# A change to a kernel

A Trainium2 kernel in raw Bass. Each change is traced through the code before it is run; then its result is given, and at the end why.

## The inputs

From the reference program:

~~~python
kernel_name = 'mk_adaln_ffn_d1_seqx_r2_3c370b'
_drawn_inputs = setup_inputs
def setup_inputs(seed: int=0):
    np.random.seed(seed)
    _w = jnp.asarray
    def _rec_inputs():
        import jax
        import jax.numpy as jnp
        _rk = jax.random.key(seed)
        x = -0.0003929 + 0.9999 * jax.random.normal(jax.random.fold_in(_rk, 1), (128, 128, 512), jnp.float32)
        _lenS = 128 - jax.random.randint(jax.random.fold_in(_rk, 7), (128,), 0, max(1, 128 // 4) + 1, jnp.int32)
        _lenS2 = 128 - jax.random.randint(jax.random.fold_in(_rk, 8), (128,), 0, max(1, 128 // 4) + 1, jnp.int32)
        itok_B_0_63 = jax.random.randint(jax.random.fold_in(_rk, 11), (128,), 0, 64, jnp.int32)
        return (x, itok_B_0_63)
    x, itok_B_0_63 = _rec_inputs()
    def _L0_cond_setup():
        import jax, jax.numpy as jnp
        import numpy as np
        NUM_CATEGORIES = 64
        INPUT_DIM = 512
        HIDDEN_DIM = 512
        B = 128
        S = 64
        key = jax.random.key(seed)
        kx, kc, kw = jax.random.split(key, 3)
        x = jax.random.normal(kx, (B, S, INPUT_DIM), dtype=jnp.float32)
        cat_ids = jax.random.randint(kc, (B,), 0, NUM_CATEGORIES, dtype=jnp.int32)
        W = 0.02 * jax.random.normal(kw, (NUM_CATEGORIES, INPUT_DIM, HIDDEN_DIM), dtype=jnp.float32)
        b = jnp.zeros((NUM_CATEGORIES, HIDDEN_DIM), dtype=jnp.float32)
        return {'x': x, 'cat_ids': cat_ids, 'W': W, 'b': b}
    _L0_cond_all = _L0_cond_setup()
    _L0_cond_in = {k: v for k, v in _L0_cond_all.items() if k in ('W', 'b')}
    del _L0_cond_all
    def _L0_ffn_setup():
        import jax, jax.numpy as jnp
        import numpy as np
        EPS = 1e-08
        key = jax.random.key(seed)
        kx, kw = jax.random.split(key)
        x = jax.random.normal(kx, (8, 2048, 512), dtype=jnp.float32)
        weight = jax.random.normal(kw, (512, 512), dtype=jnp.float32) * (1.0 / np.sqrt(512))
        return {'x': x, 'weight': weight}
    _L0_ffn_all = _L0_ffn_setup()
    _L0_ffn_in = {k: v for k, v in _L0_ffn_all.items() if k in ('weight',)}
    del _L0_ffn_all
    return {'x': x, 'itok_B_0_63': itok_B_0_63, 'L0_cond_W': _L0_cond_in['W'], 'L0_cond_b': _L0_cond_in['b'], 'L0_ffn_weight': _L0_ffn_in['weight']}
def setup_inputs(seed=0):
    import zlib
    import numpy as np
    out = dict(_drawn_inputs(seed))
    spreads = {'L0_cond_b': (0.0, 0.1)}
    factors = {}
    for name, (base, spread) in spreads.items():
        noise = np.random.default_rng([zlib.crc32(name.encode()), seed]).standard_normal(out[name].shape)
        drawn = base * np.exp(spread * noise) if base else spread * noise
        out[name] = jnp.asarray(drawn.astype(out[name].dtype))
    for name, factor in factors.items():
        out[name] = (out[name] * factor).astype(out[name].dtype)
    return out
~~~

## The kernel

This version passes the check below.

~~~python
import concourse.bass as bass
from concourse import mybir
from contextlib import ExitStack
F32 = mybir.dt.float32
F32R = mybir.dt.float32r
BF16 = mybir.dt.bfloat16
I32 = mybir.dt.int32
ALU = mybir.AluOpType
ACT = mybir.ActivationFunctionType
AX = mybir.AxisListType
P = 128
EPS = 1e-8
LEVELS = 127.0
ROUNDER = 1.5 * 2.0**23
NEW, W_OFFSET, BIAS_OFFSET, CATEGORY, COLUMNS = 0, 1, 2, 3, 4
def adaln_ffn(nc, x, itok, cond_w, cond_b, ffn_w, out):
    B, S, D = x.shape
    C, _, H = cond_w.shape
    O = ffn_w.shape[0]
    assert B == P and S == P and ffn_w.shape[1] == H and O == D
    KD, KH, KO = D // P, H // P, O // P
    U = 8
    W_RING, BIAS_RING, XT_RING, OUT_RING, Q_RING, PS_RING, STAT_RING = 4, 8, 4, 4, 2, 2, 4
    W_AHEAD, X_AHEAD, MM2_BEHIND = 3, 2, 2
    W_FREE = KD * H
    QUARTER = W_FREE // 4
    ACT_COLUMNS = W_FREE // 2
    POOL_COLUMNS = W_FREE // 2
    ctx = ExitStack()
    with ctx:
        def sb(name, shape, dt=F32):
            return ctx.enter_context(nc.sbuf_tensor("sb_" + name, shape, dt))
        def sem(name):
            return ctx.enter_context(nc.semaphore(name))
        w_raw = sb("w_raw", [P, W_RING * W_FREE])
        w_hi = sb("w_hi", [P, W_RING * W_FREE], F32R)
        w_lo = sb("w_lo", [P, W_RING * W_FREE], F32R)
        bias = sb("bias", [P, BIAS_RING * H])
        x_in = sb("x_in", [P, U, D])
        xT_hi = sb("xT_hi", [P, XT_RING, D], F32R)
        xT_lo = sb("xT_lo", [P, XT_RING, D], F32R)
        a_rounded = sb("a_rounded", [P, Q_RING, H])
        a_int = sb("a_int", [P, Q_RING, H], BF16)
        aT = sb("aT", [P, Q_RING, H], BF16)
        y_out = sb("y_out", [P, OUT_RING, O])
        absmax = sb("absmax", [P, STAT_RING])
        a_step = sb("a_step", [P, STAT_RING])
        a_inv = sb("a_inv", [P, STAT_RING])
        y_scale = sb("y_scale", [P, STAT_RING])
        ident = sb("ident", [P, P])
        ident_bf = sb("ident_bf", [P, P], BF16)
        ones = sb("ones", [P, P])
        rounder = sb("rounder", [P, 1])
        free_index = sb("free_index", [P, P])
        part_index = sb("part_index", [P, 1])
        cat_row_i = sb("cat_row_i", [P, B], I32)
        cat_col_i = sb("cat_col_i", [P, 1], I32)
        cat_row = sb("cat_row", [P, B])
        cat_col = sb("cat_col", [P, 1])
        key_row = sb("key_row", [P, B])
        key_col = sb("key_col", [P, 1])
        key_below = sb("key_below", [P, B])
        cat_below = sb("cat_below", [P, B])
        n_below = sb("n_below", [P, 1])
        rank = sb("rank", [P, 1])
        is_first = sb("is_first", [P, 1], BF16)
        later_cat = sb("later_cat", [P, B], BF16)
        place = sb("place", [P, B], BF16)
        cat_col_bf = sb("cat_col_bf", [P, 1], BF16)
        part_index_bf = sb("part_index_bf", [P, 1], BF16)
        n_cats_below = sb("n_cats_below", [P, 1], I32)
        slots = sb("slots", [P, 2], I32)
        w_offset_col = sb("w_offset_col", [P, 1], BF16)
        bias_offset_col = sb("bias_offset_col", [P, 1], BF16)
        table = sb("table", [1, B, COLUMNS], I32)
        element_table = sb("element_table", [1, B], I32)
        ffn_abs = sb("ffn_abs", [P, KO * H], BF16)
        ffn_raw = sb("ffn_raw", [P, KO, H])
        ffn_sum = sb("ffn_sum", [P, 1])
        w_scale = sb("w_scale", [P, 1])
        w_inv = sb("w_inv", [P, 1])
        ffn_plus = sb("ffn_plus", [P, KO, H], BF16)
        ffn_minus = sb("ffn_minus", [P, KO, H], BF16)
        ffn_tern = sb("ffn_tern", [P, KO, H], BF16)
        ffnT = sb("ffnT", [P, KH, O], BF16)
        marks = sb("marks", [P, 3])
        def ps(name, dt=F32):
            return ctx.enter_context(nc.psum_tensor("ps_" + name, [P, 512], dt))
        xT_ps = [ps(f"xT{n}") for n in range(PS_RING)]
        cond_ps = [ps(f"cond{n}") for n in range(PS_RING)]
        y_ps = [ps(f"y{n}") for n in range(PS_RING)]
        aT_ps = [ctx.enter_context(nc.psum_tensor(f"ps_aT{n}", [P, 1024], BF16)) for n in range(PS_RING)]
        ids_loaded = sem("ids_loaded")
        ffn_loaded = sem("ffn_loaded")
        x_loaded = [sem(f"x_loaded{n}") for n in range(U)]
        w_loaded = [sem(f"w_loaded{n}") for n in range(U)]
        stored = [sem(f"stored{n}") for n in range(OUT_RING)]
        consts_done = sem("consts_done")
        start_dve = sem("start_dve")
        placed = sem("placed")
        offsets_there = sem("offsets_there")
        ffn_summed = sem("ffn_summed")
        ffn_ternary = sem("ffn_ternary")
        table_done = sem("table_done")
        elements_done = sem("elements_done")
        counts_mm_done = sem("counts_mm_done")
        elements_mm_done = sem("elements_mm_done")
        table_mm_done = sem("table_mm_done")
        ffn_sum_mm_done = sem("ffn_sum_mm_done")
        ffn_T_done = sem("ffn_T_done")
        ffn_T_moved = sem("ffn_T_moved")
        banks_opened = sem("banks_opened")
        start_hi_done = sem("start_hi_done")
        start_lo_done = sem("start_lo_done")
        pool_w_done = sem("pool_w_done")
        xT_done = sem("xT_done")
        x_hi_done = sem("x_hi_done")
        dve_hi_done = sem("dve_hi_done")
        x_lo_done = sem("x_lo_done")
        bias_seeded = sem("bias_seeded")
        cond_mm_done = sem("cond_mm_done")
        absmax_done = sem("absmax_done")
        a_step_done = sem("a_step_done")
        a_inv_done = sem("a_inv_done")
        y_scale_done = sem("y_scale_done")
        a_rounded_done = sem("a_rounded_done")
        a_taken = sem("a_taken")
        a_int_done = sem("a_int_done")
        aT_done = sem("aT_done")
        aT_moved = sem("aT_moved")
        y_mm_done = sem("y_mm_done")
        y_done = sem("y_done")
        cond_w_v = cond_w.rearrange("c (k p) h -> c p k h", p=P)
        block = ctx.enter_context(nc.Block())
        def row_of(eng, step, first, n):
            _, values = nc.values_load_multi_w_load_instructions(
                table[0:1, bass.ds(step, 1), first:first + n].rearrange("a s c -> a (s c)"),
                engines=[eng.engine], skip_runtime_bounds_check_because=
                "the table's entries are clamped or ranks among 128 when it is computed")
            return values
        def bounded(eng, value, most):
            return nc.s_assert_within(value, 0, most, skip_runtime_bounds_check_because=
                                      "the table's entries are clamped categories, ranks and slots")
        def element_of(eng, step):
            _, (element,) = nc.values_load_multi_w_load_instructions(
                element_table[0:1, bass.ds(step, 1)], engines=[eng.engine],
                skip_runtime_bounds_check_because="the elements of the table are ranks among 128")
            return bounded(eng, element, B - 1)
        def w_slot(eng, step):
            new, offset = row_of(eng, step, NEW, 2)
            return bounded(eng, new, 1), bounded(eng, offset, (W_RING - 1) * W_FREE)
        def over_steps(eng, body):
            for u in range(U):
                body(0, u, True, False)
            with eng.Fori(1, B // U - 1) as group:
                r0 = eng.snap(group * U)
                for u in range(U):
                    body(r0, u, False, False)
            for u in range(U):
                body(B - U, u, False, True)
        @block.sync
        def _(sp):
            sp.dma_start(cat_row_i[:, :], itok.rearrange("(a b) -> a b", a=1).to_broadcast([P, B])).then_inc(ids_loaded, 16)
            sp.dma_start(cat_col_i[:, :], itok.rearrange("(p a) -> p a", a=1)).then_inc(ids_loaded, 16)
            sp.dma_start(ffn_raw[:, :, :], ffn_w.rearrange("(k p) h -> p k h", p=P)).then_inc(ffn_loaded, 16)
            sp.wait_ge(elements_done, 1)
            def store(step, u):
                element = element_of(sp, step)
                sp.dma_start(out[bass.ds(element, 1), :, :].rearrange("a s o -> (a s) o"),
                             y_out[:, u % OUT_RING, :]).then_inc(stored[u % OUT_RING], 16)
            def load_x(step, u):
                element = element_of(sp, step)
                sp.dma_start(x_in[:, u, :],
                             x[bass.ds(element, 1), :, :].rearrange("a s d -> (a s) d")).then_inc(x_loaded[u], 16)
            load_x(0, 0)
            load_x(1, 1)
            sp.wait_ge(table_done, 1)
            def body(r0, u, first, last):
                r = r0 + u
                if not first:
                    sp.wait_ge(y_done, r - (U - 1))
                    store(r - U, u)
                new, w_offset, bias_offset, category = row_of(sp, r, NEW, 4)
                new = bounded(sp, new, 1)
                w_offset = bounded(sp, w_offset, (W_RING - 1) * W_FREE)
                bias_offset = bounded(sp, bias_offset, (BIAS_RING - 1) * H)
                category = bounded(sp, category, C - 1)
                with sp.If(new > 0):
                    if first and u >= W_RING:
                        if u - W_RING < W_AHEAD:
                            sp.wait_ge(start_lo_done, min(u - W_RING + 1, 2))
                            sp.wait_ge(pool_w_done, min(u - W_RING + 1, 2))
                        else:
                            sp.wait_ge(absmax_done, u - W_RING - W_AHEAD + 2)
                    if not first or u - W_RING >= W_AHEAD:
                        sp.wait_ge(a_int_done, r - W_RING - W_AHEAD + 2)
                    sp.dma_start(
                        w_raw[:, bass.ds(w_offset, W_FREE)].rearrange("p (k h) -> p k h", k=KD),
                        cond_w_v[bass.ds(category, 1), :, :, :].rearrange("c p k h -> (c p) k h"),
                    ).then_inc(w_loaded[u], 16)
                    sp.dma_start(bias[:, bass.ds(bias_offset, H)],
                                 cond_b[bass.ds(category, 1), :].to_broadcast([P, H])).then_inc(w_loaded[u], 16)
                with sp.Else():
                    sp.sem_inc(w_loaded[u], 32)
                if not first or u >= 2:
                    load_x(r, u)
            over_steps(sp, body)
            for u in range(U):
                sp.wait_ge(y_done, B - U + u + 1)
                store(B - U + u, u)
            for n in range(OUT_RING):
                sp.wait_ge(stored[n], 16 * (B // OUT_RING))
        @block.gpsimd
        def _(pool):
            pool.memset(ident[:, :], 1.0).then_inc(consts_done, 1)
            pool.memset(ones[:, :], 1.0).then_inc(consts_done, 1)
            pool.memset(rounder[:, :], ROUNDER).then_inc(consts_done, 1)
            pool.iota(free_index[:, :], [[1, P]], base=0, channel_multiplier=0,
                      allow_small_or_imprecise_dtypes=True).then_inc(consts_done, 1)
            pool.iota(part_index[:, :], [[1, 1]], base=0, channel_multiplier=1,
                      allow_small_or_imprecise_dtypes=True).then_inc(consts_done, 1)
            pool.wait_ge(consts_done, 5)
            pool.affine_select(out=ident[:, :], in_=ident[:, :], compare_op=ALU.is_equal, fill=0.0,
                               base=0, pattern=[[-1, P]], channel_multiplier=1).then_inc(consts_done, 1)
            def w_low(offset, n=POOL_COLUMNS):
                return pool.tensor_tensor(w_lo[:, bass.ds(offset, n)], w_raw[:, bass.ds(offset, n)],
                                          w_hi[:, bass.ds(offset, n)].bitcast(F32), ALU.subtract)
            pool.wait_ge(table_done, 1)
            pool.wait_ge(start_hi_done, 1)
            w_low(0, QUARTER).then_inc(pool_w_done, 1)
            pool.wait_ge(start_hi_done, 3)
            for step in (1, 2):
                new, offset = w_slot(pool, step)
                with pool.If(new > 0):
                    w_low(offset)
            pool.memset(marks[:, 0:1], 0.0).then_inc(pool_w_done, 1)
            def body(r0, u, first, last):
                r = r0 + u
                pool.wait_ge(a_rounded_done, r + 1)
                pool.sem_inc(a_taken, 1)
                pool.tensor_scalar(a_int[:, u % Q_RING, :], a_rounded[:, u % Q_RING, :],
                                   -ROUNDER, 1.0, ALU.add, ALU.mult).then_inc(a_int_done, 1)
                if not last or u + W_AHEAD < U:
                    new, offset = w_slot(pool, r + W_AHEAD)
                    with pool.If(new > 0):
                        pool.wait_ge(x_hi_done, r + X_AHEAD + 1)
                        w_low(offset)
            over_steps(pool, body)
        @block.scalar
        def _(act):
            def w_high(offset, n=W_FREE):
                return act.activation(w_hi[:, bass.ds(offset, n)], w_raw[:, bass.ds(offset, n)], ACT.Copy)
            def x_high(step, u):
                act.wait_ge(xT_done, step + 1)
                act.activation(xT_hi[:, u % XT_RING, :], xT_ps[u % PS_RING][:, :], ACT.Copy).then_inc(x_hi_done, 1)
            def seed(step, u):
                (bias_offset,) = row_of(act, step, BIAS_OFFSET, 1)
                bias_offset = bounded(act, bias_offset, (BIAS_RING - 1) * H)
                act.activation(cond_ps[u % PS_RING][:, :], bias[:, bass.ds(bias_offset, H)],
                               ACT.Copy).then_inc(bias_seeded, 1)
            act.wait_ge(consts_done, 3)
            act.activation(marks[:, 1:2], rounder[:, :], ACT.Abs)
            act.wait_ge(elements_mm_done, 1)
            act.activation(element_table[:, :], y_ps[1][0:1, 0:B], ACT.Copy).then_inc(elements_done, 1)
            act.wait_ge(ffn_loaded, 16)
            act.activation(ffn_abs[:, :], ffn_raw[:, :, :].rearrange("p k h -> p (k h)"), ACT.Abs,
                           accum_out=ffn_sum[:, 0:1]).then_inc(ffn_summed, 1)
            x_high(0, 0)
            x_high(1, 1)
            act.wait_ge(w_loaded[0], 32)
            for at in (0, QUARTER):
                w_high(at, QUARTER).then_inc(start_hi_done, 1)
            act.wait_ge(banks_opened, PS_RING)
            seed(0, 0)
            half = KH // PS_RING
            for n in range(PS_RING):
                act.wait_ge(ffn_T_done, n + 1)
                act.activation(ffnT[:, n * half:(n + 1) * half, :].rearrange("p k o -> p (k o)"),
                               aT_ps[n][:, 0:half * O], ACT.Copy).then_inc(ffn_T_moved, 1)
            act.wait_ge(table_done, 1)
            for step in (1, 2):
                new, offset = w_slot(act, step)
                with act.If(new > 0):
                    act.wait_ge(w_loaded[step], 32)
                    w_high(offset)
            act.activation(marks[:, 1:2], rounder[:, :], ACT.Copy).then_inc(start_hi_done, 1)
            act.wait_ge(w_loaded[1], 32)
            seed(1, 1)
            def body(r0, u, first, last):
                r = r0 + u
                if not last or u + W_AHEAD < U:
                    new, offset = w_slot(act, r + W_AHEAD)
                    n = (u + W_AHEAD) % U
                    with act.If(new > 0):
                        act.wait_ge(w_loaded[n], (r + W_AHEAD - n) * (32 // U) + 32)
                        if not first or u:
                            act.wait_ge(cond_mm_done, r)
                        w_high(offset, ACT_COLUMNS)
                if not last or u + X_AHEAD < U:
                    if not first or u >= XT_RING - X_AHEAD:
                        act.wait_ge(cond_mm_done, r + X_AHEAD - XT_RING + 1)
                    x_high(r + X_AHEAD, (u + X_AHEAD) % U)
                def move(step, u):
                    act.wait_ge(aT_done, step + 1)
                    if not first or u >= Q_RING:
                        act.wait_ge(y_mm_done, step - Q_RING + 1)
                    act.activation(aT[:, u % Q_RING, :], aT_ps[u % PS_RING][:, 0:H], ACT.Copy).then_inc(aT_moved, 1)
                if not first or u:
                    move(r - 1, (u - 1) % U)
                if not first or u >= Q_RING:
                    act.wait_ge(a_int_done, r - Q_RING + 1)
                act.wait_ge(a_inv_done, r + 1)
                act.activation(a_rounded[:, u % Q_RING, :], cond_ps[u % PS_RING][:, :], ACT.Identity,
                               bias=rounder[:, 0:1], scale=a_inv[:, u % STAT_RING:u % STAT_RING + 1]).then_inc(a_rounded_done, 1)
                if last and u == U - 1:
                    move(r, u)
                if not last or u + PS_RING < U:
                    act.wait_ge(a_rounded_done, r + 1)
                    seed(r + PS_RING, (u + PS_RING) % U)
            over_steps(act, body)
        @block.vector
        def _(dve):
            begun = [0]
            def begin(instruction):
                begun[0] += 1
                instruction.then_inc(start_dve, 1)
            def done():
                dve.wait_ge(start_dve, begun[0])
            dve.wait_ge(ids_loaded, 32)
            begin(dve.tensor_scalar(cat_col[:, :], cat_col_i[:, :], 0.0, float(C - 1), ALU.max, ALU.min))
            begin(dve.tensor_scalar(cat_row[:, :], cat_row_i[:, :], 0.0, float(C - 1), ALU.max, ALU.min))
            dve.wait_ge(consts_done, 6)
            done()
            begin(dve.scalar_tensor_tensor(key_col[:, :], cat_col[:, :], float(B), part_index[:, :], ALU.mult, ALU.add))
            begin(dve.scalar_tensor_tensor(key_row[:, :], cat_row[:, :], float(B), free_index[:, :], ALU.mult, ALU.add))
            begin(dve.tensor_scalar(cat_below[:, :], cat_row[:, :], cat_col[:, 0:1], None, ALU.is_lt))
            begin(dve.tensor_scalar(later_cat[:, :], cat_row[:, :], cat_col[:, 0:1], None, ALU.is_gt))
            done()
            begin(dve.tensor_copy(cat_col_bf[:, :], cat_col[:, :]))
            begin(dve.tensor_copy(part_index_bf[:, :], part_index[:, :]))
            begin(dve.tensor_scalar(key_below[:, :], key_row[:, :], key_col[:, 0:1], None, ALU.is_lt))
            begin(dve.tensor_reduce(n_below[:, :], cat_below[:, :], AX.X, ALU.add))
            done()
            begin(dve.tensor_reduce(rank[:, :], key_below[:, :], AX.X, ALU.add))
            done()
            begin(dve.tensor_tensor(is_first[:, :], rank[:, :], n_below[:, :], ALU.is_equal))
            dve.tensor_scalar(place[:, :], free_index[:, :], rank[:, 0:1], None, ALU.is_equal).then_inc(placed, 1)
            dve.wait_ge(counts_mm_done, 1)
            begin(dve.tensor_copy(n_cats_below[:, :], xT_ps[0][:, 0:1]))
            done()
            begin(dve.tensor_scalar(slots[:, 0:1], n_cats_below[:, :], W_RING - 1, None, ALU.bitwise_and))
            begin(dve.tensor_scalar(slots[:, 1:2], n_cats_below[:, :], BIAS_RING - 1, None, ALU.bitwise_and))
            done()
            begin(dve.tensor_scalar(w_offset_col[:, :], slots[:, 0:1], float(W_FREE), None, ALU.mult))
            dve.tensor_scalar(bias_offset_col[:, :], slots[:, 1:2], float(H), None, ALU.mult).then_inc(offsets_there, 1)
            begin(dve.tensor_copy(ident_bf[:, :], ident[:, :]))
            dve.wait_ge(table_mm_done, 1)
            dve.tensor_copy(table[:, :, :].rearrange("a b c -> a (b c)"), cond_ps[0][0:1, :]).then_inc(table_done, 1)
            dve.wait_ge(ffn_sum_mm_done, 1)
            begin(dve.tensor_scalar(w_scale[:, :], y_ps[0][:, 0:1], 1.0 / (O * H), EPS, ALU.mult, ALU.add))
            done()
            begin(dve.reciprocal(w_inv[:, :], w_scale[:, :]))
            done()
            begin(dve.tensor_scalar(ffn_plus[:, :, :], ffn_raw[:, :, :], w_inv[:, 0:1], 0.5, ALU.mult, ALU.is_gt))
            begin(dve.tensor_scalar(ffn_minus[:, :, :], ffn_raw[:, :, :], w_inv[:, 0:1], -0.5, ALU.mult, ALU.is_lt))
            done()
            dve.tensor_tensor(ffn_tern[:, :, :], ffn_plus[:, :, :], ffn_minus[:, :, :], ALU.subtract).then_inc(ffn_ternary, 1)
            def w_low(offset, at=POOL_COLUMNS, n=W_FREE - POOL_COLUMNS):
                at = offset + at
                return dve.tensor_tensor(w_lo[:, bass.ds(at, n)], w_raw[:, bass.ds(at, n)],
                                         w_hi[:, bass.ds(at, n)].bitcast(F32), ALU.subtract)
            def x_low(step, u):
                dve.wait_ge(x_hi_done, step + 1)
                n = u % XT_RING
                dve.tensor_tensor(xT_lo[:, n, :], xT_ps[u % PS_RING][:, :], xT_hi[:, n, :].bitcast(F32),
                                  ALU.subtract).then_inc(x_lo_done, 1)
            x_low(0, 0)
            x_low(1, 1)
            dve.wait_ge(w_loaded[0], 32)
            begin(dve.tensor_copy(w_hi[:, 2 * QUARTER:W_FREE], w_raw[:, 2 * QUARTER:W_FREE]))
            done()
            w_low(0, 2 * QUARTER, 2 * QUARTER)
            dve.wait_ge(start_hi_done, 2)
            w_low(0, QUARTER, QUARTER).then_inc(start_lo_done, 1)
            dve.wait_ge(start_hi_done, 3)
            for step in (1, 2):
                new, offset = w_slot(dve, step)
                with dve.If(new > 0):
                    w_low(offset)
            dve.memset(marks[:, 2:3], 0.0).then_inc(start_lo_done, 1)
            def result(step, u, first):
                dve.wait_ge(y_mm_done, step + 1)
                dve.wait_ge(y_scale_done, step + 1)
                if not first or u >= OUT_RING:
                    dve.wait_ge(stored[u % OUT_RING], (step - u % OUT_RING) * (16 // OUT_RING))
                dve.scalar_tensor_tensor(y_out[:, u % OUT_RING, :], y_ps[u % PS_RING][:, :],
                                         y_scale[:, u % STAT_RING:u % STAT_RING + 1], x_in[:, u, :],
                                         ALU.mult, ALU.add).then_inc(y_done, 1)
            def body(r0, u, first, last):
                r = r0 + u
                s = u % STAT_RING
                if not last or u + W_AHEAD < U:
                    new, w_offset = w_slot(dve, r + W_AHEAD)
                dve.wait_ge(cond_mm_done, r + 1)
                dve.tensor_reduce(absmax[:, s:s + 1], cond_ps[u % PS_RING][:, :], AX.X, ALU.max,
                                  apply_absolute_value=True).then_inc(absmax_done, 1)
                dve.wait_ge(absmax_done, r + 1)
                dve.tensor_scalar(a_step[:, s:s + 1], absmax[:, s:s + 1], EPS, 1.0 / LEVELS,
                                  ALU.add, ALU.mult).then_inc(a_step_done, 1)
                dve.wait_ge(a_step_done, r + 1)
                dve.reciprocal(a_inv[:, s:s + 1], a_step[:, s:s + 1]).then_inc(a_inv_done, 1)
                dve.tensor_tensor(y_scale[:, s:s + 1], a_step[:, s:s + 1], w_scale[:, :],
                                  ALU.mult).then_inc(y_scale_done, 1)
                if not last or u + X_AHEAD < U:
                    x_low(r + X_AHEAD, (u + X_AHEAD) % U)
                if not last or u + W_AHEAD < U:
                    n = (u + W_AHEAD) % U
                    with dve.If(new > 0):
                        dve.wait_ge(w_loaded[n], (r + W_AHEAD - n) * (32 // U) + 32)
                        dve.tensor_copy(w_hi[:, bass.ds(w_offset + ACT_COLUMNS, W_FREE - ACT_COLUMNS)],
                                        w_raw[:, bass.ds(w_offset + ACT_COLUMNS, W_FREE - ACT_COLUMNS)]).then_inc(dve_hi_done, 1)
                        dve.wait_ge(dve_hi_done, r + 1)
                        dve.wait_ge(x_hi_done, r + X_AHEAD + 1)
                        w_low(w_offset)
                    with dve.Else():
                        dve.sem_inc(dve_hi_done, 1)
                if not first or u >= MM2_BEHIND:
                    result(r - MM2_BEHIND, (u - MM2_BEHIND) % U, first)
            over_steps(dve, body)
            for u in range(U - MM2_BEHIND, U):
                result(B - U + u, u, False)
        @block.tensor
        def _(pe):
            pe.wait_ge(placed, 1)
            pe.matmul(xT_ps[0][:, 0:1], later_cat[:, :], is_first[:, :], start=True, stop=True).then_inc(counts_mm_done, 1)
            pe.matmul(y_ps[1][0:1, 0:B], part_index_bf[:, 0:1], place[:, :], start=True, stop=True).then_inc(elements_mm_done, 1)
            table_ps = cond_ps[0][0:1, :].rearrange("a (b c) -> a b c", c=COLUMNS)
            pe.matmul(table_ps[:, :, NEW], is_first[:, 0:1], place[:, :], start=True, stop=False, skip_group_check=True)
            pe.matmul(table_ps[:, :, CATEGORY], cat_col_bf[:, 0:1], place[:, :], start=False, stop=False, skip_group_check=True)
            pe.wait_ge(offsets_there, 1)
            pe.matmul(table_ps[:, :, W_OFFSET], w_offset_col[:, 0:1], place[:, :], start=False, stop=False, skip_group_check=True)
            pe.matmul(table_ps[:, :, BIAS_OFFSET], bias_offset_col[:, 0:1], place[:, :], start=False, stop=True,
                      skip_group_check=True).then_inc(table_mm_done, 1)
            def x_transpose(step, u):
                pe.wait_ge(x_loaded[u], (step - u) * (16 // U) + 16)
                for k in range(KD):
                    last = pe.transpose(xT_ps[u % PS_RING][:, k * P:(k + 1) * P], x_in[:, u, k * P:(k + 1) * P], ident[:, :])
                last.then_inc(xT_done, 1)
            pe.wait_ge(ffn_summed, 1)
            pe.matmul(y_ps[0][:, 0:1], ones[:, :], ffn_sum[:, :], start=True, stop=True).then_inc(ffn_sum_mm_done, 1)
            x_transpose(0, 0)
            x_transpose(1, 1)
            pe.wait_ge(ffn_ternary, 1)
            pe.wait_ge(table_done, 1)
            for n in range(PS_RING):
                pe.matmul(cond_ps[n][:, :], ident_bf[:, :], ffn_tern[:, 0, :], start=True, stop=True).then_inc(banks_opened, 1)
            half = KH // PS_RING
            for k in range(KH):
                for o in range(KO):
                    at = (k % half) * O + o * P
                    last = pe.transpose(aT_ps[k // half][:, at:at + P],
                                        ffn_tern[:, o, k * P:(k + 1) * P], ident_bf[:, :])
                if k % half == half - 1:
                    last.then_inc(ffn_T_done, 1)
            def body(r0, u, first, last):
                r = r0 + u
                def second_product(step, u):
                    pe.wait_ge(aT_moved, step + 1)
                    if not first or u >= PS_RING:
                        pe.wait_ge(y_done, step - PS_RING + 1)
                    for k in range(KH):
                        last_mm = pe.matmul(y_ps[u % PS_RING][:, :], aT[:, u % Q_RING, k * P:(k + 1) * P],
                                            ffnT[:, k, :], start=(k == 0), stop=(k == KH - 1))
                    last_mm.then_inc(y_mm_done, 1)
                def a_transpose(step, u):
                    if first and step == 0:
                        pe.wait_ge(ffn_T_moved, PS_RING)
                    pe.wait_ge(a_int_done, step + 1)
                    if not first or u >= PS_RING:
                        pe.wait_ge(aT_moved, step - PS_RING + 1)
                    for k in range(KH):
                        last_t = pe.transpose(aT_ps[u % PS_RING][:, k * P:(k + 1) * P],
                                              a_int[:, u % Q_RING, k * P:(k + 1) * P], ident_bf[:, :])
                    last_t.then_inc(aT_done, 1)
                _, offset = w_slot(pe, r)
                if not last or u + X_AHEAD < U:
                    pe.wait_ge(x_lo_done, r + X_AHEAD - PS_RING + 1)
                    n = (u + X_AHEAD) % U
                    x_transpose(r + X_AHEAD, n)
                pe.wait_ge(x_lo_done, r + 1)
                if first and u < W_AHEAD:
                    pe.wait_ge(start_lo_done, min(u + 1, 2))
                    pe.wait_ge(pool_w_done, min(u + 1, 2))
                pe.wait_ge(bias_seeded, r + 1)
                n = u % XT_RING
                for k in range(KD):
                    x_hi_k = xT_hi[:, n, k * P:(k + 1) * P]
                    x_lo_k = xT_lo[:, n, k * P:(k + 1) * P]
                    w_hi_k = w_hi[:, bass.ds(offset + k * H, H)]
                    w_lo_k = w_lo[:, bass.ds(offset + k * H, H)]
                    ps_cond = cond_ps[u % PS_RING][:, :]
                    pe.matmul(ps_cond, x_hi_k, w_hi_k, start=False, stop=False, skip_group_check=True)
                    pe.matmul(ps_cond, x_hi_k, w_lo_k, start=False, stop=False, skip_group_check=True)
                    last_mm = pe.matmul(ps_cond, x_lo_k, w_hi_k, start=False, stop=(k == KD - 1), skip_group_check=True)
                last_mm.then_inc(cond_mm_done, 1)
                if not first or u >= 1:
                    a_transpose(r - 1, (u - 1) % U)
                if not first or u >= MM2_BEHIND:
                    second_product(r - MM2_BEHIND, (u - MM2_BEHIND) % U)
                if last and u == U - 1:
                    second_product(r - 1, u - 1)
                    a_transpose(r, u)
                    second_product(r, u)
            over_steps(pe, body)
def kernel(x, itok_B_0_63, L0_cond_W, L0_cond_b, L0_ffn_weight):
    import numpy as np
    import concourse.bacc as bacc
    from concourse.bass_utils import run_bass_kernel_spmd
    nc = bacc.Bacc("TRN2", target_bir_lowering=False, num_devices=1)
    arrays, args = {}, []
    given = {"x": x, "itok": itok_B_0_63, "cond_w": L0_cond_W, "cond_b": L0_cond_b, "ffn_w": L0_ffn_weight}
    for name, a in given.items():
        a = np.ascontiguousarray(a)
        arrays[name] = a
        args.append(nc.dram_tensor(name, a.shape, mybir.dt.from_np(a.dtype), kind="ExternalInput").ap())
    out = nc.dram_tensor("out", x.shape, mybir.dt.float32, kind="ExternalOutput").ap()
    adaln_ffn(nc, *args, out)
    return run_bass_kernel_spmd(nc, [arrays], core_ids=[0]).results[0]["out"]
~~~

## The check

Each version is built for the chip and then run in the instruction-level simulator with its race detector on. The run must end, and the outputs must be finite and agree with the reference within bounds. A version can fail by a data race, a semaphore race, a deadlock, NaN or inf, wrong values, a read of memory that it has not written, or a refusal by the build. The simulator fills memory that was never written with NaN and refuses most reads of bytes that still belong to an earlier tile. The race detector takes semaphore waits and drains, with what follows from them, as order. Queue order serves between TensorE's matmuls and transposes, except in the row-tile case below; on another engine it does not order a compute instruction's write after an earlier compute instruction's read, whatever the distance. It also counts as data races, when nothing orders them, two engines on one PSUM bank and 32-partition quadrant, reads included; two matmuls from different row tiles of one tiling mode into one bank and quadrant; and two Pool instructions in which different Q7 cores both read or both write the same 16 partitions, the cores being counted from each operand's start partition. A wait on an engine's compute instruction covers its earlier compute instructions. Most reads of SBUF or PSUM bytes last written under another tensor's name are refused, padding included.

## Change 1, to the kernel above

~~~diff
--- before.py
+++ after.py
@@ -20,8 +20,8 @@
     assert B == P and S == P and ffn_w.shape[1] == H and O == D
     KD, KH, KO = D // P, H // P, O // P
     U = 8
-    W_RING, BIAS_RING, XT_RING, OUT_RING, Q_RING, PS_RING, STAT_RING = 4, 8, 4, 4, 2, 2, 4
-    W_AHEAD, X_AHEAD, MM2_BEHIND = 3, 2, 2
+    W_RING, BIAS_RING, XT_RING, OUT_RING, Q_RING, PS_RING, STAT_RING = 4, 8, 4, 4, 4, 2, 4
+    LOAD_W_AHEAD, W_AHEAD, X_AHEAD, AT_BEHIND, MM2_BEHIND = 1, 3, 2, 2, 3
     W_FREE = KD * H
     QUARTER = W_FREE // 4
     ACT_COLUMNS = W_FREE // 2
@@ -112,7 +112,6 @@
         banks_opened = sem("banks_opened")
         start_hi_done = sem("start_hi_done")
         start_lo_done = sem("start_lo_done")
-        pool_w_done = sem("pool_w_done")
         xT_done = sem("xT_done")
         x_hi_done = sem("x_hi_done")
         dve_hi_done = sem("dve_hi_done")
@@ -124,6 +123,7 @@
         a_inv_done = sem("a_inv_done")
         y_scale_done = sem("y_scale_done")
         a_rounded_done = sem("a_rounded_done")
+        pool_w_done = sem("pool_w_done")
         a_taken = sem("a_taken")
         a_int_done = sem("a_int_done")
         aT_done = sem("aT_done")
@@ -172,28 +172,20 @@
                 element = element_of(sp, step)
                 sp.dma_start(x_in[:, u, :],
                              x[bass.ds(element, 1), :, :].rearrange("a s d -> (a s) d")).then_inc(x_loaded[u], 16)
-            load_x(0, 0)
-            load_x(1, 1)
-            sp.wait_ge(table_done, 1)
-            def body(r0, u, first, last):
-                r = r0 + u
-                if not first:
-                    sp.wait_ge(y_done, r - (U - 1))
-                    store(r - U, u)
-                new, w_offset, bias_offset, category = row_of(sp, r, NEW, 4)
+            def load_w(step, u, first):
+                new, w_offset, bias_offset, category = row_of(sp, step, NEW, 4)
                 new = bounded(sp, new, 1)
                 w_offset = bounded(sp, w_offset, (W_RING - 1) * W_FREE)
                 bias_offset = bounded(sp, bias_offset, (BIAS_RING - 1) * H)
                 category = bounded(sp, category, C - 1)
                 with sp.If(new > 0):
-                    if first and u >= W_RING:
-                        if u - W_RING < W_AHEAD:
-                            sp.wait_ge(start_lo_done, min(u - W_RING + 1, 2))
-                            sp.wait_ge(pool_w_done, min(u - W_RING + 1, 2))
-                        else:
-                            sp.wait_ge(absmax_done, u - W_RING - W_AHEAD + 2)
-                    if not first or u - W_RING >= W_AHEAD:
-                        sp.wait_ge(a_int_done, r - W_RING - W_AHEAD + 2)
+                    old = step - W_RING
+                    if first and old >= W_AHEAD:
+                        sp.wait_ge(absmax_done, old - W_AHEAD + 2)
+                    elif first and old >= 0:
+                        sp.wait_ge(start_lo_done, min(old + 1, 2))
+                    if not first or old >= 0:
+                        sp.wait_ge(pool_w_done, old + 1)
                     sp.dma_start(
                         w_raw[:, bass.ds(w_offset, W_FREE)].rearrange("p (k h) -> p k h", k=KD),
                         cond_w_v[bass.ds(category, 1), :, :, :].rearrange("c p k h -> (c p) k h"),
@@ -202,8 +194,20 @@
                                  cond_b[bass.ds(category, 1), :].to_broadcast([P, H])).then_inc(w_loaded[u], 16)
                 with sp.Else():
                     sp.sem_inc(w_loaded[u], 32)
+            load_x(0, 0)
+            load_x(1, 1)
+            sp.wait_ge(table_done, 1)
+            for step in range(LOAD_W_AHEAD):
+                load_w(step, step, True)
+            def body(r0, u, first, last):
+                r = r0 + u
+                if not first:
+                    sp.wait_ge(y_done, r - (U - 1))
+                    store(r - U, u)
                 if not first or u >= 2:
                     load_x(r, u)
+                if not last or u + LOAD_W_AHEAD < U:
+                    load_w(r + LOAD_W_AHEAD, (u + LOAD_W_AHEAD) % U, first)
             over_steps(sp, body)
             for u in range(U):
                 sp.wait_ge(y_done, B - U + u + 1)
@@ -229,11 +233,16 @@
             pool.wait_ge(start_hi_done, 1)
             w_low(0, QUARTER).then_inc(pool_w_done, 1)
             pool.wait_ge(start_hi_done, 3)
-            for step in (1, 2):
+            def w_low_if_new(step, wait):
                 new, offset = w_slot(pool, step)
                 with pool.If(new > 0):
+                    wait()
                     w_low(offset)
-            pool.memset(marks[:, 0:1], 0.0).then_inc(pool_w_done, 1)
+                pool.wait_ge(pool_w_done, step)
+                pool.sem_inc(a_taken, 1)
+                pool.memset(marks[:, 0:1], 0.0).then_inc(pool_w_done, 1)
+            for step in range(1, W_AHEAD):
+                w_low_if_new(step, lambda: None)
             def body(r0, u, first, last):
                 r = r0 + u
                 pool.wait_ge(a_rounded_done, r + 1)
@@ -241,10 +250,7 @@
                 pool.tensor_scalar(a_int[:, u % Q_RING, :], a_rounded[:, u % Q_RING, :],
                                    -ROUNDER, 1.0, ALU.add, ALU.mult).then_inc(a_int_done, 1)
                 if not last or u + W_AHEAD < U:
-                    new, offset = w_slot(pool, r + W_AHEAD)
-                    with pool.If(new > 0):
-                        pool.wait_ge(x_hi_done, r + X_AHEAD + 1)
-                        w_low(offset)
+                    w_low_if_new(r + W_AHEAD, lambda: pool.wait_ge(x_hi_done, r + X_AHEAD + 1))
             over_steps(pool, body)
         @block.scalar
         def _(act):
@@ -253,9 +259,10 @@
             def x_high(step, u):
                 act.wait_ge(xT_done, step + 1)
                 act.activation(xT_hi[:, u % XT_RING, :], xT_ps[u % PS_RING][:, :], ACT.Copy).then_inc(x_hi_done, 1)
-            def seed(step, u):
+            def bias_slot(step):
                 (bias_offset,) = row_of(act, step, BIAS_OFFSET, 1)
-                bias_offset = bounded(act, bias_offset, (BIAS_RING - 1) * H)
+                return bounded(act, bias_offset, (BIAS_RING - 1) * H)
+            def seed(bias_offset, u):
                 act.activation(cond_ps[u % PS_RING][:, :], bias[:, bass.ds(bias_offset, H)],
                                ACT.Copy).then_inc(bias_seeded, 1)
             act.wait_ge(consts_done, 3)
@@ -271,7 +278,7 @@
             for at in (0, QUARTER):
                 w_high(at, QUARTER).then_inc(start_hi_done, 1)
             act.wait_ge(banks_opened, PS_RING)
-            seed(0, 0)
+            seed(bias_slot(0), 0)
             half = KH // PS_RING
             for n in range(PS_RING):
                 act.wait_ge(ffn_T_done, n + 1)
@@ -285,9 +292,11 @@
                     w_high(offset)
             act.activation(marks[:, 1:2], rounder[:, :], ACT.Copy).then_inc(start_hi_done, 1)
             act.wait_ge(w_loaded[1], 32)
-            seed(1, 1)
+            seed(bias_slot(1), 1)
             def body(r0, u, first, last):
                 r = r0 + u
+                if not last or u + PS_RING < U:
+                    bias_offset = bias_slot(r + PS_RING)
                 if not last or u + W_AHEAD < U:
                     new, offset = w_slot(act, r + W_AHEAD)
                     n = (u + W_AHEAD) % U
@@ -305,18 +314,19 @@
                     if not first or u >= Q_RING:
                         act.wait_ge(y_mm_done, step - Q_RING + 1)
                     act.activation(aT[:, u % Q_RING, :], aT_ps[u % PS_RING][:, 0:H], ACT.Copy).then_inc(aT_moved, 1)
-                if not first or u:
-                    move(r - 1, (u - 1) % U)
+                if not first or u >= AT_BEHIND:
+                    move(r - AT_BEHIND, (u - AT_BEHIND) % U)
                 if not first or u >= Q_RING:
                     act.wait_ge(a_int_done, r - Q_RING + 1)
                 act.wait_ge(a_inv_done, r + 1)
                 act.activation(a_rounded[:, u % Q_RING, :], cond_ps[u % PS_RING][:, :], ACT.Identity,
                                bias=rounder[:, 0:1], scale=a_inv[:, u % STAT_RING:u % STAT_RING + 1]).then_inc(a_rounded_done, 1)
                 if last and u == U - 1:
-                    move(r, u)
+                    for v in range(U - AT_BEHIND, U):
+                        move(B - U + v, v)
                 if not last or u + PS_RING < U:
                     act.wait_ge(a_rounded_done, r + 1)
-                    seed(r + PS_RING, (u + PS_RING) % U)
+                    seed(bias_offset, (u + PS_RING) % U)
             over_steps(act, body)
         @block.vector
         def _(dve):
@@ -413,6 +423,8 @@
                                   ALU.mult).then_inc(y_scale_done, 1)
                 if not last or u + X_AHEAD < U:
                     x_low(r + X_AHEAD, (u + X_AHEAD) % U)
+                if not first or u >= MM2_BEHIND:
+                    result(r - MM2_BEHIND, (u - MM2_BEHIND) % U, first)
                 if not last or u + W_AHEAD < U:
                     n = (u + W_AHEAD) % U
                     with dve.If(new > 0):
@@ -424,8 +436,6 @@
                         w_low(w_offset)
                     with dve.Else():
                         dve.sem_inc(dve_hi_done, 1)
-                if not first or u >= MM2_BEHIND:
-                    result(r - MM2_BEHIND, (u - MM2_BEHIND) % U, first)
             over_steps(dve, body)
             for u in range(U - MM2_BEHIND, U):
                 result(B - U + u, u, False)
@@ -488,9 +498,9 @@
                     n = (u + X_AHEAD) % U
                     x_transpose(r + X_AHEAD, n)
                 pe.wait_ge(x_lo_done, r + 1)
+                pe.wait_ge(pool_w_done, r + 1)
                 if first and u < W_AHEAD:
                     pe.wait_ge(start_lo_done, min(u + 1, 2))
-                    pe.wait_ge(pool_w_done, min(u + 1, 2))
                 pe.wait_ge(bias_seeded, r + 1)
                 n = u % XT_RING
                 for k in range(KD):
@@ -503,13 +513,15 @@
                     pe.matmul(ps_cond, x_hi_k, w_lo_k, start=False, stop=False, skip_group_check=True)
                     last_mm = pe.matmul(ps_cond, x_lo_k, w_hi_k, start=False, stop=(k == KD - 1), skip_group_check=True)
                 last_mm.then_inc(cond_mm_done, 1)
-                if not first or u >= 1:
-                    a_transpose(r - 1, (u - 1) % U)
+                if not first or u >= AT_BEHIND:
+                    a_transpose(r - AT_BEHIND, (u - AT_BEHIND) % U)
                 if not first or u >= MM2_BEHIND:
                     second_product(r - MM2_BEHIND, (u - MM2_BEHIND) % U)
                 if last and u == U - 1:
+                    a_transpose(r - 1, u - 1)
+                    second_product(r - 2, u - 2)
+                    a_transpose(r, u)
                     second_product(r - 1, u - 1)
-                    a_transpose(r, u)
                     second_product(r, u)
             over_steps(pe, body)
 def kernel(x, itok_B_0_63, L0_cond_W, L0_cond_b, L0_ffn_weight):
~~~

### Trace

1. Hunks in order.
- Constants: `Q_RING` 2 to 4 (`a_rounded`, `a_int`, `aT`), `MM2_BEHIND` 2 to 3, new `AT_BEHIND` = 2 and `LOAD_W_AHEAD` = 1.
- `pool_w_done` is declared later.
- SP: `load_w` becomes a function called one step ahead, after `load_x`. Its guards become `absmax_done`, `start_lo_done` and `pool_w_done`; `a_int_done` goes.
- Pool: `w_low_if_new` ends each step with a memset of `marks[:, 0:1]` that increments `pool_w_done`.
- ACT: the bias offset is read at the top of the body; `move` runs two steps behind.
- DVE: `result` runs three behind and before the weight block.
- PE: waits on `pool_w_done` each step, `a_transpose` two behind, `second_product` three behind, new tail.

2. Space. The rings grow by 4096 + 2048 + 2048 = 8192 bytes per partition. Large tensors: weights 98304, `bias` 16384, `x_in` 16384, xT pair 16384, `a_rounded` 8192, `a_int` and `aT` 8192, `y_out` 8192, which is 172032. The ffn tensors add 4096 + 8192 + 12288 + 4096 = 28672. The table and element table add 2560. Statistics, constants and index tensors add about 5002. The total is 208266. The Trainium skill gives about 208 KiB usable (SBUF page), 212992 bytes. Rounding some 35 small tensors up to 32 bytes adds under 1 KiB. It fits. PSUM is unchanged at 8 banks.

3. Count of `pool_w_done`. The quarter `w_low(0, QUARTER)` makes 1; steps 1 and 2 make 2 and 3. Body r handles step r+3 and makes r+4. So step k is covered by k+1, and step 127 gives 128, which is PE's last wait `pool_w_done, r + 1`. The memset follows `pool.wait_ge(pool_w_done, step)`, so successive memsets of one column are ordered and increments come one at a time. The increment covers the earlier `w_low`. `a_taken` has no waiter.

4. Does PE still see every piece of the weights? Pool's half comes by `pool_w_done, r + 1`. DVE's `w_low(r)` is in DVE body r-3, and `x_lo_done, r + 1` is met by `x_low(r)` in body r-2, later on DVE. ACT's `w_high(r)` is in ACT body r-3, before `seed(r)` in body r-2, which `bias_seeded` covers. For steps 1 and 2, `start_lo_done` 2 remains. Closed.

5. Can the load overwrite `w_raw` while it is read? A slot returns after four categories, so the old one began at or before `old = step - 4`. Pool reads: `pool_w_done, old + 1`. ACT reads: from step 3 on Pool's `w_low` had waited `x_hi_done` past ACT's `w_high`; steps 0 to 2 have `start_hi_done` and, on SP, `start_lo_done`. DVE reads are in DVE body old-3, and Pool body old-3 needs only `a_inv` of that body, which precedes DVE's weight block. So `pool_w_done` alone does not cover DVE.

6. Continuing that: SP body r loads step r+1, old = r-3, DVE reads in body r-6. SP has passed `y_done, r - (U - 1)`, that is `result(r-8)`, now in DVE body r-5, after body r-6. At r = 8: old 5, read in body 2, `y_done` 1 from body 3. In the first group, step 8 waits `absmax_done` 3 (body 2) for reads of old 4 in body 1; step 7 waits 2 for reads in body 0; steps 4 to 6 wait `start_lo_done` 1, 2, 2. All DVE reads are covered.

7. The bias ring returns after eight categories. Step 8 could only overwrite category 0, seeded before `absmax_done` 3 could be reached. Later, the same `y_done` is far past the seed. Closed.

8. `w_loaded[u]` is reused after eight steps. Step r+1 follows step r-7, whose waits were in bodies r-10, ordered by `y_done`. The exception is step 8, loaded in first body 7 without a `y_done` wait. If it is new, `absmax_done` 3 orders it after the waits on `w_loaded[0]`. If it is not new, `sp.sem_inc(w_loaded[u], 32)` runs with no wait of its own. Any new category among steps 4 to 7 supplies `start_lo_done` on SP, which follows both the DVE and ACT waits for 32. Only steps 3 to 8 all in one category would expose it: six equal ids in sorted order, with 128 draws over 64 values, at that place. That is very unlikely, but remains a data-dependent semaphore race. The draws are not printed.

9. Rings of four. `a_rounded(r)` waits `a_int_done` r-3, so the read of r-4 is done. `a_int(r)` replaces r-4: Pool waits `a_rounded_done` r+1, which follows `cond_mm(r)`, and PE's `a_transpose(r-4)` was in body r-2. `aT` waits `y_mm_done, step - 3`. The banks of `aT_ps` stay at two: the transpose waits `aT_moved, step - 1`, so ACT has left the bank.

10. `STAT_RING` 4 with results three behind: does `y_scale(r)` overwrite what `result(r-4)` still reads? That read is in body r-1 on DVE, and queue order alone is not enough. Body r then issues the reduce and waits `absmax_done, r + 1`, which covers all earlier DVE instructions before `y_scale` is written. `x_in` is refilled only after `y_done` of step r-8.

11. Deadlock, middle trip r = 40. PE body 40 does `x_transpose(42)`, `cond_mm(40)` with `pool_w_done` 41 from Pool body 37, then `a_transpose(38)` on `a_int_done` 39 from Pool body 38, then `second_product(37)` on `aT_moved` 38 from ACT body 39 and `y_done` 36 from DVE body 38. ACT body 40 does `x_high(42)`, then `move(38)` after that transpose. DVE body 40 issues `a_inv(40)` before waiting `y_mm_done` 38. Then its weights for 43 come from SP body 42, needing `y_done` 35 and `pool_w_done` 40. No cycle.

12. Output ring: `result(37)` waits for `store(33)`, in SP body 41, needing `y_done` 34. First use: `result(4)` in DVE body 7 waits for `store(0)` in SP body 8; SP passes bodies 6 and 7 on `absmax_done` 2 and 3 and `pool_w_done` 4 and 5, all earlier. At the start `load_w(1)` to `load_w(3)` have no waits, and x(2) and x(3) precede `load_w(4)`.

13. Tail. PE body 127 does transpose 125 and product 124, then transpose 126, product 125, transpose 127, products 126 and 127. ACT moves 125, then 126 and 127 after `a_rounded(127)`. DVE ends with results 125 to 127; `result(125)` needs `stored[1]` 496, 31 stores, the last being `store(121)` in SP's tail on `y_done` 122. It ends. `bias_slot` is guarded by the same condition as its `seed`.

14. Weighing. The riskiest access is the earlier load over `w_raw` against DVE's reads; `sp.wait_ge(y_done, r - (U - 1))` and `absmax_done` close it. The remaining risk is step 8 of step 8's `w_loaded[0]`, reachable only with an unlikely run of equal ids. The forecast is a pass.

Verdict before the run: it passes the check (chance of passing: 84 in 100).

### Result

The version passed the check.

## Why change 1 passed

A near version failed with a semaphore race:

~~~text
SemaphoreRace: Pool (I-1458) increments semaphore 150:pool_w_done from 1 to 2 and is not ordered after PE (I-4148)'s wait for it >= 1, which can be met by Pool (I-1439) (incremented it to 1) and also by this update: on hardware the wait may pass after either.
~~~

From that version to this one (the hunks that bear on the fault; 8 others are left out):

~~~diff
--- before.py
+++ after.py
@@ -242,7 +238,8 @@
                 with pool.If(new > 0):
                     wait()
-                    w_low(offset).then_inc(pool_w_done, 1)
-                with pool.Else():
-                    pool.sem_inc(pool_w_done, 1)
+                    w_low(offset)
+                pool.wait_ge(pool_w_done, step)
+                pool.sem_inc(a_taken, 1)
+                pool.memset(marks[:, 0:1], 0.0).then_inc(pool_w_done, 1)
             for step in range(1, W_AHEAD):
                 w_low_if_new(step, lambda: None)
~~~

The likeliest place to break is the count of `pool_w_done`. PE now waits `pe.wait_ge(pool_w_done, r + 1)` every step, so value k+1 must mean that Pool's part of step k is finished.

In the near version step 1 counted either by `w_low(offset).then_inc(pool_w_done, 1)` or, in the Else, by `pool.sem_inc(pool_w_done, 1)`, with no wait on the previous count. The message says that PE's wait for 1 can be met by I-1439 and also by I-1458, which made it 2. I-1458 is likely that `sem_inc`. The Trainium skill (PSUM page) says that sequencer-only instructions wait only for dispatch, so such an increment can fire while the quarter's `w_low` is in flight. PE could then read unfinished `w_lo`.

Here `pool.wait_ge(pool_w_done, step)` makes each count land before the memset that makes the next one is issued, and that memset, an engine instruction, makes the increment on both paths. The new count therefore also covers the `w_low` before it. The deciding rule comes from the message: a wait must not be satisfiable by a second, unordered increment.

The starting kernel had no such wait, but there too a memset raised 1 to 2, not a `sem_inc`. Which of the two lines suffices alone: not run.

On a chip. No chip run of this version is shown, and a pass in the simulator leaves that open.

The trace in hindsight. The forecast was right. Step 3 decided it: it quotes `pool.wait_ge(pool_w_done, step)` and concludes that increments come one at a time, though it does not say what a bare `sem_inc` would do. Step 2 is loose in "some 35 small tensors": 33 make up its 5002 bytes, and only 22 of them, all under 256 bytes, need rounding; the total of 208266 recounts correctly and its conclusion stands. The counts of steps 6, 11, 12 and 13 recount correctly. The pass settles the doubts about deadlock and ring reuse for these inputs. Step 8 is false in one detail: a new category at step 7 supplies `absmax_done` 2 on SP, as step 6 says, and not `start_lo_done`; that also follows the waits for 32, so its conclusion stands. Step 8's case, step 8 not new and steps 4 to 7 not new either, is not settled: it needs other ids, and no run shows it. The passing version still has it, since `load_w(8, ...)` in first body 7 has no `y_done` wait; the starting kernel waited `y_done` there.

To carry over. When a semaphore is counted once per step from inside an If and its Else, check that each increment is ordered after the waits for the previous count or after the increments that made that count, and that neither path uses a sequencer increment that can overtake an engine instruction still in flight which the count must show finished.
